# A change to a kernel

A Trainium2 kernel in raw Bass. Each change is traced through the code before it is run; then its result is given, and at the end why.

## The inputs

From the reference program:

~~~python
kernel_name = 'mk_adaln_d1_jaxref_r8_dc63f4'
~~~

The reference program's inputs, by name, type and shape:

~~~text
L0_attn_x: float32 [2, 1024, 128]
L0_attn_Wq: float32 [128, 128]
L0_attn_bq: float32 [128]
L0_attn_Wk: float32 [128, 128]
L0_attn_bk: float32 [128]
L0_attn_Wv: float32 [128, 128]
L0_attn_bv: float32 [128]
L0_attn_Wo: float32 [128, 128]
L0_attn_bo: float32 [128]
L0_ffn_router_w: float32 [128, 16]
L0_ffn_router_b: float32 [16]
L0_ffn_w1: float32 [16, 128, 256]
L0_ffn_b1: float32 [16, 256]
L0_ffn_w2: float32 [16, 256, 128]
L0_ffn_b2: float32 [16, 128]
L0_c: float32 [2, 128]
L0_wmod: float32 [128, 768]
~~~

## The kernel

This version passes the check below. Parts that the changes do not touch are left out, as marked.

~~~python
from contextlib import ExitStack
import concourse.bass as bass
from concourse import mybir
F32 = mybir.dt.float32
F32R = mybir.dt.float32r
BF16 = mybir.dt.bfloat16
ALU = mybir.AluOpType
ACT = mybir.ActivationFunctionType
AX = mybir.AxisListType
P = 128
B, T, C = 2, 1024, 128
H, D = 16, 8
E, I = 16, 256
TOPK = 4
TB = 512
NBLK = B * T // TB
NT = B * T // P
BT = TB // P
HG = 4
NG = H // HG
KT = T // P
NSTEP = NBLK * NG
VW = 32
TERMS = 6
ROWS = D * TERMS
SHIFT = 64
NSHIFT = 2
UNITS = KT * HG
MAXU = HG * BT
RING = 8
NBUF = 3
Q_ROWS = (slice(0, 5, 2), slice(1, 4, 2), slice(5, 6))
K_ROWS = (slice(3, 6), slice(0, 2), slice(2, 3))
ICH = I // P
EPS = 1e-5
LOOPS = (NSTEP - 4) // NBUF
MAX_PLAN = (2, 2, 2, 2, 2, 2, 2, 2)
SHIFT_AT = (3, 5, 6)
MAX_FROM = tuple(sum(MAX_PLAN[:k]) for k in range(KT + 1))
def block_program(nc: bass.Bass, x, wqkT, bqk, wvT, bv, woT, bo, router_w, router_b, w1, b1T, w2, b2,
                  cT, wmod, cos, sin, ident, identb, select, out):
    ctx = ExitStack()
    with ctx:
        def sb(name, shape, dt=F32):
            return ctx.enter_context(nc.sbuf_tensor(name, shape, dt))
        passing = ExitStack()
        projecting = ExitStack()
        def sbp(name, shape, dt=F32):
            return projecting.enter_context(nc.sbuf_tensor(name, shape, dt))
        def sba(name, shape, dt=F32):
            return passing.enter_context(nc.sbuf_tensor(name, shape, dt))
        def psum(name, shape, dt=F32):
            return ctx.enter_context(nc.psum_tensor(name, shape, dt))
        def sem(name):
            return ctx.enter_context(nc.semaphore(name))
        q_rows = nc.dram_tensor("q_rows", [NBLK, H * D, TERMS, TB], BF16, kind="Internal").ap()
        k_rows = nc.dram_tensor("k_rows", [B, H * D, TERMS, T], BF16, kind="Internal").ap()
        x_sb = sb("x_sb", [P, NT, C])
        xn = sb("xn", [P, NT, C])
        id_f = sb("id_f", [P, P])
        id_b = sb("id_b", [P, P], BF16)
        wqk_sb = sb("wqk_sb", [P, 4, C])
        bqk_sb = sb("bqk_sb", [P, 4])
        wv_sb = sb("wv_sb", [P, C])
        bv_sb = sb("bv_sb", [P, C])
        wo_sb = sb("wo_sb", [P, C])
        wo_g = sb("wo_g", [P, B, C])
        bo_sb = sb("bo_sb", [P, C])
        bo_g = sb("bo_g", [P, B, C])
        cT_sb = sb("cT_sb", [P, B])
        silu_e = sb("silu_e", [P, B])
        silu_d = sb("silu_d", [P, B])
        silu_r = sb("silu_r", [P, B])
        silu_c = sb("silu_c", [P, B])
        silu_w = sb("silu_w", [P, B, P])
        ones_w = sb("ones_w", [P, P])
        wmod_sb = sb("wmod_sb", [P, 6, C])
        mod = sb("mod", [P, 6, B])
        raw_a = sb("raw_a", [P, B, C])
# ... lines 80 to 89 left out
        rstd = sb("rstd", [P, NT])
        neg_max = [sb(f"neg_max{i}", [P, MAXU]) for i in range(NBUF)]
        shift_parts = [sb(f"shift_parts{i}", [P, MAXU, NSHIFT], BF16) for i in range(NBUF)]
        rden = sb("rden", [P, BT * HG])
        attn = sb("attn", [P, NT, C])
# ... lines 95 to 129 left out
        v_all = sba("v_all", [P, NT, H * D])
        Qs = [sba(f"Qs{i}", [P, HG, TB], BF16) for i in range(NBUF)]
        Ks = [sba(f"Ks{i}", [P, HG, T], BF16) for i in range(NBUF)]
        Vs = [sba(f"Vs{i}", [P, KT, HG, VW]) for i in range(NBUF)]
        ones_row = sba("ones_row", [NSHIFT, T], BF16)
        zrow = sba("zrow", [NSHIFT, HG * TB], BF16)
# ... lines 136 to 147 left out
        bank_s = [psum(f"bank_s{i}", [P, TB]) for i in range(2)]
        bank_m = [psum(f"bank_m{i}", [P, 2 * TB]) for i in range(2)]
        bank_o = psum("bank_o", [P, TB])
        bank_x = psum("bank_x", [P, TB])
        shift_psum = bank_x[:, :].bitcast(BF16)[SHIFT:SHIFT + NSHIFT, 0:TB]
        bank_w = [bank_m[0][:, 0:TB], bank_m[0][:, TB:2 * TB], bank_m[1][:, 0:TB], bank_x[:, :]]
        bank_e = [bank_s[0][:, :], bank_s[1][:, :]]
        bank_e_last = bank_e + [bank_m[1][:, TB:2 * TB]]
        bank_y = [bank_s[0][:, :], bank_s[1][:, :], bank_o[:, :], bank_x[:, :]]
        bank_h = [bank_m[0][:, 0:TB], bank_m[0][:, TB:2 * TB]]
        bank_c = [bank_m[1][:, 0:TB], bank_m[1][:, TB:2 * TB]]
        bank_r = bank_h
        in_mod = sem("in_mod")
# ... lines 161 to 191 left out
        rows_out = sem("rows_out")
        staged = [sem(f"staged{i}") for i in range(NBUF)]
        v_staged = sem("v_staged")
        max_mm = sem("max_mm")
        max_ok = sem("max_ok")
        shift_hi = sem("shift_hi")
        shift_lo = sem("shift_lo")
# ... lines 199 to 247 left out
        N_MOD = 12
        GROUPS = (range(0, NBLK - 1), range(NBLK - 1, NBLK))
        TOP_BASE = (0, 2 * (NBLK - 1) * BT + 8, 2 * NBLK * BT + 16)
        N_MODIN, N_PROJ, N_CONST, N_LATE = 2, 5, 5, 5
        N_ZEROED = 3 * NBUF + 2
        REGULAR = [(p, n) for p in range(2) for n in range(NBLK)]
        BEGINNING = [(0, n) for n in range(NBLK - 1)] + [(1, n) for n in range(NBLK - 2)] \
            + [(0, NBLK - 1), (1, NBLK - 2), (1, NBLK - 1)]
        def wait(eng, s, value):
            if isinstance(value, int) and value <= 0:
                return
            eng.wait_ge(s, value)
        N_STORES = 3 * (1 + 2)
        def by_steps(eng, first, count, body, begun=False):
            lone = range(first, first + 2) if first == 0 else range(first + count - 2, first + count)
            rest = [m for m in range(first, first + count) if m not in lone]
            if first == 0:
                for m in lone[begun:]:
                    body(m, m % NBUF)
            with eng.Fori(0, len(rest) // NBUF) as i:
                for k in range(NBUF):
                    body(i * NBUF + (rest[0] + k), (rest[0] + k) % NBUF)
            if first != 0:
                for m in lone:
                    body(m, m % NBUF)
        def stage(sp, b, m, p):
            wait(sp, score_mm, (m - NBUF + 1) * UNITS)
            heads = bass.ds((m & (NG - 1)) * (HG * D), HG * D)
            sp.dma_start(Qs[p][0:ROWS, :, :], q_rows.rearrange("n r e t -> (n r) e t")[bass.ds(m * (HG * D), HG * D), :, :]
                         .rearrange("(h d) e t -> (d e) h t", h=HG)).then_inc(staged[p], 16)
            sp.dma_start(Ks[p][0:ROWS, :, :], k_rows[b, heads, :, :]
                         .rearrange("(h d) e t -> (d e) h t", h=HG)).then_inc(staged[p], 16)
            sp.dma_start(Qs[p][SHIFT:SHIFT + NSHIFT, :, :],
                         zrow[:, :].rearrange("p (h t) -> p h t", h=HG)).then_inc(staged[p], 16)
        def load_weights(sp, e, p):
            wait(sp, w_lo_ok, (e - 1) * 2)
            sp.dma_start(w_st[p][:, 0, :],
                         w1[bass.ds(e, 1), :, :].rearrange("e c i -> (e c) i")).then_inc(w_in[p], 16)
            sp.dma_start(w_st[p][:, 1, :].rearrange("p (h c) -> p h c", h=ICH),
                         w2[bass.ds(e, 1), :, :].rearrange("e (h p) c -> p (e h) c", h=ICH)).then_inc(w_in[p], 16)
        def cut_weights(pool, e, p, nth, used):
            pool.wait_ge(w_in[p], nth * 32)
            wait(pool, y_mm, used)
            pool.tensor_tensor(bias[p][:, :], b1_sb[:, bass.ds(e * ICH, ICH)], ones_w[:, 0:ICH],
                               ALU.mult).then_inc(bias_ok, 1)
            for w in range(2):
                pool.tensor_tensor(w_hi[p][:, w, :], w_st[p][:, w, :],
                                   ones_w[:, 0:1].broadcast_to([P, I]), ALU.mult).then_inc(w_hi_ok, 1)
                pool.wait_ge(w_hi_ok, e * 2 + (w + 1))
                pool.tensor_tensor(w_lo[p][:, w, :], w_st[p][:, w, :], w_hi[p][:, w, :].bitcast(F32),
                                   ALU.subtract).then_inc(w_lo_ok, 1)
        block = ctx.enter_context(nc.Block())
        @block.sync
        def _(sp):
            x_t = x.rearrange("b (n p) c -> p (b n) c", p=P)
            sp.dma_start(x_sb[:, 0:KT, :], x_t[:, 0:KT, :]).then_inc(in_x[0], 16)
            sp.dma_start(cT_sb[:, :], cT).then_inc(in_mod, 16)
            sp.dma_start(wmod_sb[:, :, :], wmod.rearrange("k (j c) -> k j c", j=6)).then_inc(in_mod, 16)
# ... lines 306 to 311 left out
            sp.dma_start(bv_sb[:, :], bv.partition_broadcast(P)).then_inc(in_proj, 16)
            sp.dma_start(x_sb[:, KT:2 * KT, :], x_t[:, KT:2 * KT, :]).then_inc(in_x[1], 16)
            sp.dma_start(id_b[:, :], identb).then_inc(in_consts, 16)
            sp.dma_start(wo_sb[:, :], woT).then_inc(in_consts, 16)
# ... lines 316 to 319 left out
            for p in range(NBUF):
                for hh in range(HG):
                    sp.dma_start(Ks[p][SHIFT:SHIFT + NSHIFT, hh, :], ones_row[:, :]).then_inc(ones_ok, 16)
            sp.dma_start(b1_sb[:, :], b1T).then_inc(in_late, 16)
            for i in range(3):
                sp.dma_start(b2_sb[i * E:(i + 1) * E, :], b2).then_inc(in_late, 16)
            sp.dma_start(select_sb[:, :, :], select.rearrange("k (e m) -> k e m", e=E)).then_inc(in_late, 16)
            for b in range(B):
                sp.wait_ge(part_hi, 4 * (b + 1))
                sp.wait_ge(part_mid, 4 * (b + 1))
                sp.wait_ge(part_lo, 4 * (b + 1))
                for heads in ((slice(0, HG * D), slice(HG * D, H * D)) if b == 0 else (slice(0, H * D),)):
                    for part in range(3):
                        terms = len(range(TERMS)[K_ROWS[part]])
                        sp.dma_start(k_rows[b, heads, K_ROWS[part], :],
                                     k_part[heads, part, 2 * b:2 * b + 2, :].rearrange("p j t -> p (j t)")
                                     .unsqueeze(1).broadcast_to([heads.stop - heads.start, terms, T])).then_inc(rows_out, 16)
                        terms = len(range(TERMS)[Q_ROWS[part]])
                        for j in range(2):
                            sp.dma_start(q_rows[2 * b + j, heads, Q_ROWS[part], :],
                                         q_part[heads, part, 2 * b + j, :]
                                         .unsqueeze(1).broadcast_to([heads.stop - heads.start, terms, TB])).then_inc(rows_out, 16)
                    if b == 0 and heads.start == 0:
                        sp.wait_ge(rows_out, 16 * N_STORES)
                        sp.wait_ge(ones_ok, 16 * NBUF * HG)
# ... lines 345 to 358 left out
        def _(pool):
# ... lines 360 to 362 left out
            pool.memset(ones_row[:, :], 1.0).then_inc(zeroed, 1)
            pool.memset(Ks[0][:, :, :].bitcast(F32), 0.0).then_inc(zeroed, 1)
            pool.memset(Qs[0][:, :, :].bitcast(F32), 0.0).then_inc(zeroed, 1)
            pool.wait_ge(const_ok, 2)
            for b in range(B):
                pool.wait_ge(ln_eps, b + 1)
                r = slice(b * KT, (b + 1) * KT)
                pool.tensor_tensor(rstd[:, r], veps[:, r], neg_half[:, r], ALU.pow).then_inc(ln_rstd, 1)
            for p in range(1, NBUF):
                pool.memset(Ks[p][:, :, :].bitcast(F32), 0.0).then_inc(zeroed, 1)
                pool.memset(Qs[p][:, :, :].bitcast(F32), 0.0).then_inc(zeroed, 1)
            for p in range(NBUF):
                pool.memset(Vs[p][:, :, :, :], 0.0).then_inc(zeroed, 1)
# ... lines 376 to 379 left out
            def cut(n, w):
                k = 2 * n + w
                part = (q_part, k_part)[w]
                pool.wait_ge(part_hi, k + 1)
                wait(pool, part_mid, k - 1)
                wait(pool, part_lo, k - 1)
                pool.tensor_tensor(rest[:, w, :], roped[:, w, :], part[:, 0, n, :], ALU.subtract).then_inc(part_rest, 1)
                pool.wait_ge(part_rest, k + 1)
                pool.wait_ge(part_mid, k + 1)
                pool.tensor_tensor(part[:, 2, n, :], rest[:, w, :], part[:, 1, n, :], ALU.subtract).then_inc(part_lo, 1)
# ... lines 390 to 392 left out
            def stage_v(b, m, p):
                wait(pool, pv_mm, (m - NBUF + 1) * KT)
                pool.tensor_copy(Vs[p][:, :, :, 0:D],
                                 v_all[:, b * KT:(b + 1) * KT, bass.ds((m & (NG - 1)) * (HG * D), HG * D)]
                                 .rearrange("p k (h d) -> p k h d", h=HG)).then_inc(v_staged, 1)
            for b in range(B):
                pool.wait_ge(v_ok, 2 * (b + 1))
                if b == 1:
# ... lines 401 to 406 left out
                    for c in range(B):
                        r = slice(c * KT, (c + 1) * KT)
                        pool.tensor_tensor(x_sb[:, r, :], x_sb[:, r, :],
                                           bo_g[:, c, :].unsqueeze(1).broadcast_to([P, KT, C]), ALU.add).then_inc(xbias_ok, 1)
                by_steps(pool, b * 2 * NG, 2 * NG, lambda m, p, b=b: stage_v(b, m, p))
            pool.wait_ge(in_late, 16 * N_LATE)
# ... lines 413 to 422 left out
                    cut_weights(pool, pair * 2 + p, p, pair + 1, (pair * 2 + p - 1) * NBLK)
        @block.scalar
        def _(act):
            act.wait_ge(in_mod, 16 * N_MODIN)
            act.activation(silu_e[:, :], cT_sb[:, :], ACT.Exp, scale=-1.0).then_inc(silu_exp, 1)
            def modulate_h(n):
                b = n // 2
                act.wait_ge(xT_mm, n + 1)
                act.activation(hT[:, n * TB:(n + 1) * TB], bank_o[:, :], ACT.Identity,
                               bias=mod[:, 0, b:b + 1], scale=mod[:, 1, b:b + 1]).then_inc(hT_ok, 1)
            def first_parts(n):
                for w in range(2):
                    part = (q_part, k_part)[w]
                    act.wait_ge(rope_sum, 2 * n + w + 1)
                    act.copy(part[:, 0, n, :], roped[:, w, :]).then_inc(part_hi, 1)
                for w in range(2):
                    part = (q_part, k_part)[w]
                    act.wait_ge(part_rest, 2 * n + w + 1)
                    act.copy(part[:, 1, n, :], rest[:, w, :]).then_inc(part_mid, 1)
            act.wait_ge(mod_ok, 3)
            modulate_h(0)
            modulate_h(1)
            first_parts(0)
            modulate_h(2)
            modulate_h(3)
            for n in (1, 2, 3):
                first_parts(n)
            def put_shift(m, q, hh):
                act.wait_ge(shift_tr, m * HG + hh + 1)
                act.copy(Qs[q][SHIFT:SHIFT + NSHIFT, hh, :], shift_psum).then_inc(shift_ok, 1)
            def act_step(n, p, first, last):
                banks = bank_e_last if last else bank_e
                for kt in range(KT):
                    wait(act, pv_mm, n * KT + kt - 1)
                    for hh in range(HG):
                        u = kt * HG + hh
                        act.wait_ge(score_mm, n * UNITS + u + 1)
                        act.activation(prob[:, u % RING, :], banks[u % len(banks)], ACT.Exp,
                                       scale=float(D) ** -0.5).then_inc(exp_ok, 1)
                        if kt == 0 and hh == 2 and not first:
                            act.wait_ge(pv_mm, n * KT)
                            wait(act, o_tr, n - 1)
                            act.copy(oT[:, :], bank_o[:, :]).then_inc(oT_ok, 1)
                            put_shift(n, p, HG - 1)
                        if hh == 0 and kt - 1 in SHIFT_AT and not last:
                            put_shift(n + 1, (p + 1) % NBUF, SHIFT_AT.index(kt - 1))
            def out_projection(n):
                act.wait_ge(a_tr, n + 1)
                act.copy(attnT[:, n, :], bank_w[n]).then_inc(aT_ok, 1)
            def modulate_h2(n):
                b = n // 2
                act.wait_ge(x2_tr, n + 1)
                act.activation(h2f[:, n, :], bank_w[n], ACT.Identity,
                               bias=mod[:, 3, b:b + 1], scale=mod[:, 4, b:b + 1]).then_inc(h2_ok, 1)
                act.wait_ge(h2_ok, n + 1)
                act.copy(h2_hi[:, n * TB:(n + 1) * TB], h2f[:, n, :]).then_inc(h2hi_ok, 1)
            def route_exp(gi):
                r = slice(GROUPS[gi][0] * BT, (GROUPS[gi][-1] + 1) * BT)
                act.wait_ge(lmax_ok, 2 * (gi + 1))
                act.activation(ext[:, r, 0:E], shifted[:, r, :], ACT.Exp).then_inc(rexp_ok, 1)
            act.wait_ge(ext_init, 1)
            for hh in range(HG):
                put_shift(0, 0, hh)
            act_step(0, 0, True, False)
            act_step(1, 1, False, False)
            with act.Fori(0, LOOPS) as i:
                for k in range(2, 2 + NBUF):
                    act_step(i * NBUF + k, k % NBUF, False, False)
            act_step(NSTEP - 2, (NSTEP - 2) % NBUF, False, False)
            act_step(NSTEP - 1, (NSTEP - 1) % NBUF, False, True)
            route_exp(0)
            act.wait_ge(pv_mm, NSTEP * KT)
            act.wait_ge(o_tr, NSTEP - 1)
            act.copy(oT[:, :], bank_o[:, :]).then_inc(oT_ok, 1)
            def take_weights(n):
                act.wait_ge(comb_tr, n + 1)
                act.copy(combT[0:3 * E, n * TB:(n + 1) * TB],
                         bank_w[n].bitcast(BF16)[0:3 * E, 0:TB]).then_inc(combT_ok, 1)
            out_projection(NBLK - 1)
            for n in GROUPS[0]:
                take_weights(n)
            def expert_step(e, s, k, p, n):
                q = k % 2
                for c in range(ICH):
                    act.wait_ge(h_mm, s * ICH + c + 1)
                    wait(act, gc_ok, (s - 2) * ICH + c + 1)
                    if c == 0 and n == 0:
                        act.wait_ge(bias_ok, e + 1)
                    act.activation(g_sb[:, q, c, :], bank_h[c], ACT.Gelu,
# ... lines 512 to 533 left out
        def _(dve):
# ... lines 535 to 537 left out
            def statistics(b):
                dve.wait_ge(in_x[b], 16)
                for t in range(b * KT, (b + 1) * KT):
                    dve.bn_stats(stats[:, t, :], x_sb[:, t, :]).then_inc(ln_stat, 1)
                dve.wait_ge(ln_stat, (b + 1) * KT)
                for t in range(b * KT, (b + 1) * KT):
                    dve.bn_aggr(mv[:, t, :], stats[:, t, :]).then_inc(ln_mv, 1)
                dve.wait_ge(ln_mv, (b + 1) * KT)
                r = slice(b * KT, (b + 1) * KT)
                dve.tensor_scalar(veps[:, r], mv[:, r, 1], EPS, None, ALU.add).then_inc(ln_eps, 1)
            statistics(0)
# ... lines 549 to 565 left out
            def gates():
                dve.wait_ge(mod_ok, 4)
                for base, raw, s2, mg, gate in ((4, raw_a[:, :, :], sgn[:, :, :], mag[:, :, :], ga_b[:, :, :]),
                                                (8, mod[:, 5, :], gsgn[:, :], gmag[:, :], gb_c[:, :])):
                    dve.tensor_scalar(s2, raw, 0.0, 2.0, ALU.is_ge, ALU.mult).then_inc(mod_ok, 1)
                    dve.scalar_tensor_tensor(out=mg, in0=raw, scalar=-1.0, in1=raw, op0=ALU.mult, op1=ALU.max).then_inc(mod_ok, 1)
                    dve.wait_ge(mod_ok, base + 2)
                    dve.tensor_scalar(mg, mg, 0.25, None, ALU.max).then_inc(mod_ok, 1)
                    dve.wait_ge(mod_ok, base + 3)
                    dve.scalar_tensor_tensor(out=gate, in0=s2, scalar=-1.0, in1=mg, op0=ALU.add, op1=ALU.mult).then_inc(mod_ok, 1)
            def normalise(b):
                dve.wait_ge(ln_rstd, b + 1)
                for t in range(b * KT, (b + 1) * KT):
                    dve.tensor_scalar(xn[:, t, :], x_sb[:, t, :], mv[:, t, 0:1], rstd[:, t:t + 1],
                                      ALU.subtract, ALU.mult).then_inc(ln_done, 1)
            def rope(n):
                half = slice((n % 2) * TB, (n % 2 + 1) * TB)
                for w in range(2):
                    k = 2 * n + w
                    wait(dve, rope_sum, k - 1)
                    dve.wait_ge(qk_mm, 2 * k + 1)
                    dve.scalar_tensor_tensor(out=rope_a[:, w, :], in0=bank_m[w][:, 0:TB], scalar=bqk_sb[:, 2 * w:2 * w + 1],
                                             in1=cos_sb[:, half], op0=ALU.add, op1=ALU.mult).then_inc(rope_half, 1)
                    dve.wait_ge(qk_mm, 2 * k + 2)
                    dve.scalar_tensor_tensor(out=rope_b[:, w, :], in0=bank_m[w][:, TB:2 * TB],
                                             scalar=bqk_sb[:, 2 * w + 1:2 * w + 2],
                                             in1=sin_sb[:, half], op0=ALU.add, op1=ALU.mult).then_inc(rope_half, 1)
                    dve.wait_ge(rope_half, 2 * k + 2)
                    wait(dve, part_hi, k - 1)
                    wait(dve, part_rest, k - 1)
                    dve.tensor_tensor(roped[:, w, :], rope_a[:, w, :], rope_b[:, w, :], ALU.add).then_inc(rope_sum, 1)
            def value_bias(n):
                dve.wait_ge(v_mm, n + 1)
                dve.tensor_tensor(v_all[:, n * BT:(n + 1) * BT, :], bank_x[:, :].rearrange("p (t c) -> p t c", t=BT),
                                  bv_sb[:, :].unsqueeze(1).broadcast_to([P, BT, C]), ALU.add).then_inc(v_ok, 1)
# ... lines 601 to 603 left out
            dve.wait_ge(in_proj, 16 * N_PROJ)
            dve.wait_ge(in_rope, 32)
            rope(0)
            rope(1)
            value_bias(0)
            value_bias(1)
            rope(2)
            rope(3)
            value_bias(2)
            value_bias(3)
            def maxima(m, q, r):
                dve.wait_ge(max_mm, m * MAXU + r + 1)
                wait(dve, shift_lo, (m - NBUF) * HG + r // BT + 1)
                dve.tensor_reduce(neg_max[q][:, r:r + 1], bank_m[r % 2][:, :], AX.X, ALU.max,
                                  negate=True).then_inc(max_ok, 1)
                if r % BT == BT - 1:
                    hh = r // BT
                    cols = slice(hh * BT, (hh + 1) * BT)
                    dve.wait_ge(max_ok, m * MAXU + r + 1)
                    wait(dve, shift_tr, (m - NBUF) * HG + hh + 1)
                    dve.tensor_copy(shift_parts[q][:, cols, 0], neg_max[q][:, cols]).then_inc(shift_hi, 1)
                    dve.wait_ge(shift_hi, m * HG + hh + 1)
                    dve.tensor_tensor(shift_parts[q][:, cols, 1], neg_max[q][:, cols], shift_parts[q][:, cols, 0],
                                      ALU.subtract).then_inc(shift_lo, 1)
            def divide(n, where):
                dve.wait_ge(o_tr, n + 1)
                wait(dve, attn_ok, n)
                o4 = bank_x[:, :].rearrange("p (t h w) -> p t h w", t=BT, h=HG)
                dve.reciprocal(rden[:, :].rearrange("p (t h) -> p t h", t=BT), o4[:, :, :, D]).then_inc(rden_ok, 1)
                dve.wait_ge(rden_ok, n + 1)
                dve.tensor_tensor(where, o4[:, :, :, 0:D],
                                  rden[:, :].rearrange("p (t h) -> p t h", t=BT).unsqueeze(3).broadcast_to([P, BT, HG, D]),
                                  ALU.mult).then_inc(attn_ok, 1)
            attn_g = attn[:, :, :].rearrange("p (n t) c -> p n t c", n=NBLK)
            def attn_at(n):
                return attn_g[:, bass.ds((n & (NSTEP - NG)) >> 2, 1), :, bass.ds((n & (NG - 1)) * (HG * D), HG * D)]\
                    .rearrange("p n t (h d) -> p (n t) h d", h=HG)
            def dve_step(n, p, first):
                for r in range(MAXU):
                    maxima(n + 1, (p + 1) % NBUF, r)
                    if r == 4 and not first:
                        divide(n - 1, attn_at(n - 1))
            def residual(gi):
                tiles = range(GROUPS[gi][0] * BT, (GROUPS[gi][-1] + 1) * BT)
                for n in GROUPS[gi]:
                    dve.wait_ge(wo_mm, n + 1)
                    dve.wait_ge(xbias_ok, B)
                    b = slice(n * BT, (n + 1) * BT)
                    dve.tensor_tensor(x1[:, b, :], bank_w[n].rearrange("p (t c) -> p t c", t=BT), x_sb[:, b, :],
                                      ALU.add).then_inc(x1_ok, 1)
                for n in GROUPS[gi]:
                    dve.wait_ge(x1_ok, n + 1)
                    for t in range(n * BT, (n + 1) * BT):
                        dve.bn_stats(stats[:, t, :], x1[:, t, :]).then_inc(st2, 1)
                for t in tiles:
                    dve.wait_ge(st2, t + 1)
                    dve.bn_aggr(mv[:, t, :], stats[:, t, :]).then_inc(mv2, 1)
                r = slice(tiles[0], tiles[-1] + 1)
                dve.wait_ge(mv2, tiles[-1] + 1)
                dve.tensor_scalar(veps[:, r], mv[:, r, 1], EPS, None, ALU.add).then_inc(eps2, 1)
            def normalise2(gi):
                dve.wait_ge(rstd2, gi + 1)
                for t in range(GROUPS[gi][0] * BT, (GROUPS[gi][-1] + 1) * BT):
                    dve.tensor_scalar(xn[:, t, :], x1[:, t, :], mv[:, t, 0:1], rstd[:, t:t + 1],
                                      ALU.subtract, ALU.mult).then_inc(xn2, 1)
            def low_half(n):
                dve.wait_ge(h2hi_ok, n + 1)
                cols = slice(n * TB, (n + 1) * TB)
                dve.tensor_tensor(h2_lo[:, cols], h2f[:, n, :], h2_hi[:, cols].bitcast(F32), ALU.subtract).then_inc(h2lo_ok, 1)
            def route(gi):
                tiles = range(GROUPS[gi][0] * BT, (GROUPS[gi][-1] + 1) * BT)
                count = len(tiles)
                r = slice(tiles[0], tiles[-1] + 1)
                for n in GROUPS[gi]:
                    b = slice(n * BT, (n + 1) * BT)
                    dve.wait_ge(route_mm, n + 1)
                    dve.wait_ge(in_consts, 16 * N_CONST)
                    dve.tensor_tensor(logit[:, b, :], bank_w[n][:, 0:BT * E].rearrange("p (t e) -> p t e", t=BT),
                                      rb_sb[:, :].unsqueeze(1).broadcast_to([P, BT, E]), ALU.add).then_inc(logit_ok, 1)
                dve.wait_ge(logit_ok, GROUPS[gi][-1] + 1)
                dve.tensor_reduce(neg_lmax[:, r], logit[:, r, :], AX.X, ALU.max, negate=True).then_inc(lmax_ok, 1)
                dve.wait_ge(lmax_ok, 2 * gi + 1)
                dve.tensor_tensor(shifted[:, r, :], logit[:, r, :],
                                  neg_lmax[:, r].unsqueeze(2).broadcast_to([P, count, E]), ALU.add).then_inc(lmax_ok, 1)
            def choose(gi):
                tiles = range(GROUPS[gi][0] * BT, (GROUPS[gi][-1] + 1) * BT)
                count, r, base = len(tiles), slice(tiles[0], tiles[-1] + 1), TOP_BASE[gi]
                dve.wait_ge(rexp_ok, gi + 1)
                for t in tiles:
                    dve.max(top8[:, t, :], ext[:, t, :]).then_inc(top_ok, 1)
                dve.wait_ge(top_ok, base + count)
                dve.memset(top8[:, r, TOPK:8], -1.0).then_inc(top_ok, 1)
                dve.wait_ge(top_ok, base + count + 1)
                for t in tiles:
                    dve.match_replace(marked[:, t, :], top8[:, t, :], ext[:, t, :], -2.0).then_inc(top_ok, 1)
            def weigh(gi):
                tiles = range(GROUPS[gi][0] * BT, (GROUPS[gi][-1] + 1) * BT)
                count, r, base = len(tiles), slice(tiles[0], tiles[-1] + 1), TOP_BASE[gi]
                dve.wait_ge(top_ok, base + 2 * count + 1)
                dve.scalar_tensor_tensor(out=chosen[:, r, :], in0=marked[:, r, 0:E], scalar=-2.0, in1=ext[:, r, 0:E],
# ... lines 704 to 718 left out
                dve.tensor_tensor(comb_parts[:, r, 2, :], comb_r[:, r, :], comb_parts[:, r, 1, :], ALU.subtract).then_inc(top_ok, 1)
            for r in range(MAXU):
                maxima(0, 0, r)
            dve_step(0, 0, True)
            dve_step(1, 1, False)
            gates()
# ... lines 725 to 792 left out
        def _(pe):
            pe.wait_ge(in_mod, 16 * N_MODIN)
            pe.wait_ge(silu_step, 3)
            for j in range(6):
                mm = pe.matmul(bank_s[0][:, j * B:(j + 1) * B], wmod_sb[:, j, :], silu_c[:, :], start=True, stop=True)
            mm.then_inc(mod_mm, 1)
            pe.wait_ge(silu_wide, B)
            for b in range(B):
                mm = pe.matmul(bank_s[1][:, b * C:(b + 1) * C], silu_w[:, b, :], wmod_sb[:, 2, :], start=True, stop=True)
            mm.then_inc(mod_mm, 1)
            def transpose_x(n):
                pe.wait_ge(ln_done, (n + 1) * BT)
                wait(pe, hT_ok, n)
                for t in range(BT):
                    mm = pe.transpose(bank_o[:, t * P:(t + 1) * P], xn[:, n * BT + t, :], id_f[:, :])
                mm.then_inc(xT_mm, 1)
            def project(n):
                cols = slice(n * TB, (n + 1) * TB)
                pe.wait_ge(hT_ok, n + 1)
                for w in range(2):
                    for j in range(2):
                        wait(pe, rope_half, 4 * (n - 1) + 2 * w + j + 1)
                        pe.matmul(bank_m[w][:, j * TB:(j + 1) * TB], wqk_sb[:, 2 * w + j, :], hT[:, cols],
                                  start=True, stop=True).then_inc(qk_mm, 1)
            def project_v(n):
                wait(pe, v_ok, n)
                for t in range(BT):
                    tok = n * TB + t * P
                    mm = pe.matmul(bank_x[:, t * C:(t + 1) * C], hT[:, tok:tok + P], wv_sb[:, :], start=True, stop=True)
                mm.then_inc(v_mm, 1)
            pe.wait_ge(in_proj, 16 * N_PROJ)
            transpose_x(0)
            transpose_x(1)
            project(0)
            project(1)
            transpose_x(2)
            transpose_x(3)
            project_v(0)
            project_v(1)
            project(2)
            project(3)
            project_v(2)
            project_v(3)
            def max_unit(m, q, r):
                hh, t = r // BT, r % BT
                wait(pe, max_ok, m * MAXU + r - 1)
                for half in range(2):
                    mm = pe.matmul(bank_m[r % 2][:, half * TB:(half + 1) * TB], Qs[q][:, hh, t * P:(t + 1) * P],
                                   Ks[q][:, hh, half * TB:(half + 1) * TB], start=True, stop=True)
                mm.then_inc(max_mm, 1)
            def turn_shift(m, q, hh):
                pe.wait_ge(shift_lo, m * HG + hh + 1)
                wait(pe, shift_ok, m * HG + hh)
                for t in range(BT):
                    mm = pe.transpose(shift_psum[:, t * P:(t + 1) * P], shift_parts[q][:, hh * BT + t, :], id_b[:, :])
                mm.then_inc(shift_tr, 1)
            def scores(n, p, kt, hh, last):
                u = kt * HG + hh
                banks = bank_e_last if last else bank_e
                if last and u == len(bank_e):
                    pe.wait_ge(max_ok, NSTEP * MAXU)
                else:
                    back = len(bank_e) if u < len(bank_e) else len(banks)
                    wait(pe, exp_ok, n * UNITS + (u + 1 - back))
                if kt == 0:
                    pe.wait_ge(shift_ok, n * HG + hh + 1)
                pe.matmul(banks[u % len(banks)], Ks[p][:, hh, kt * P:(kt + 1) * P], Qs[p][:, hh, :],
                          start=True, stop=True).then_inc(score_mm, 1)
            def products(n, p, kt):
                pe.wait_ge(exp_ok, n * UNITS + (kt + 1) * HG)
                if kt == 0:
                    pe.wait_ge(v_staged, n + 1)
                    wait(pe, oT_ok, n)
                for hh in range(HG):
                    mm = pe.matmul(bank_o[hh * VW:(hh + 1) * VW, :], Vs[p][:, kt, hh, :],
                                   prob[:, (kt * HG + hh) % RING, :], start=(kt == 0), stop=(kt == KT - 1))
                mm.then_inc(pv_mm, 1)
            def turn_sums(n):
                pe.wait_ge(oT_ok, n + 1)
                wait(pe, attn_ok, n)
                for t in range(BT):
                    mm = pe.transpose(bank_x[:, t * P:(t + 1) * P], oT[:, t * P:(t + 1) * P], id_f[:, :])
                mm.then_inc(o_tr, 1)
            def turn_attention(n):
                for t in range(BT):
                    mm = pe.transpose(bank_w[n][:, t * P:(t + 1) * P], attn[:, n * BT + t, :], id_f[:, :])
                mm.then_inc(a_tr, 1)
            def out_product(n):
                pe.wait_ge(gate_ok, 2 * B)
                pe.wait_ge(aT_ok, n + 1)
                for t in range(BT):
                    mm = pe.matmul(bank_w[n][:, t * C:(t + 1) * C], attnT[:, n, t * P:(t + 1) * P], wo_g[:, n // 2, :],
                                   start=True, stop=True)
                mm.then_inc(wo_mm, 1)
            def turn_normalised(n):
                pe.wait_ge(xn2, (n + 1) * BT)
                for t in range(BT):
                    mm = pe.transpose(bank_w[n][:, t * P:(t + 1) * P], xn[:, n * BT + t, :], id_f[:, :])
                mm.then_inc(x2_tr, 1)
            def router(n):
                pe.wait_ge(h2_ok, n + 1)
                for t in range(BT):
                    mm = pe.matmul(bank_w[n][:, t * E:(t + 1) * E], h2f[:, n, t * P:(t + 1) * P], rw_sb[:, :],
                                   start=True, stop=True)
                mm.then_inc(route_mm, 1)
            def turn_weights(n):
                pe.wait_ge(top_ok, TOP_BASE[1 if n in GROUPS[0] else 2])
                for t in range(BT):
                    mm = pe.transpose(bank_w[n].bitcast(BF16)[0:3 * E, t * P:(t + 1) * P],
                                      comb_parts[:, n * BT + t, :, :].rearrange("p a e -> p (a e)"), id_b[:, :])
                mm.then_inc(comb_tr, 1)
            def pe_step(n, p, turn, first, last):
                m, q = n + 1, (p + 1) % NBUF
                for kt in range(KT):
                    units = [] if last else list(range(MAX_FROM[kt], MAX_FROM[kt + 1]))
                    scores(n, p, kt, 0, last)
                    scores(n, p, kt, 1, last)
                    if kt == 0 and not last:
                        pe.wait_ge(staged[q], (turn + 1) * 48)
                    if len(units) > 1:
                        max_unit(m, q, units.pop(0))
                    scores(n, p, kt, 2, last)
                    if last and kt > 0:
                        scores(n, p, kt, 3, last)
                    if kt > 0:
                        products(n, p, kt - 1)
                    elif not first:
                        products(n - 1, (p - 1) % NBUF, KT - 1)
                        turn_shift(n, p, HG - 1)
                    if len(units) > 1:
                        max_unit(m, q, units.pop(0))
                    if kt == 0 or not last:
                        scores(n, p, kt, 3, last)
                    for r in units:
                        max_unit(m, q, r)
                    if kt == 1 and not first:
                        turn_sums(n - 1)
                    if kt in SHIFT_AT and not last:
                        if kt == SHIFT_AT[0]:
                            wait(pe, attn_ok, n)
                        turn_shift(m, q, SHIFT_AT.index(kt))
                    if last and kt == 0:
                        for b in GROUPS[0]:
                            turn_attention(b)
                    if last and kt == 1:
                        for b in GROUPS[0]:
                            out_product(b)
                    if last and kt == 7:
                        for b in GROUPS[0]:
                            router(b)
                    if last and kt == 5:
                        for b in GROUPS[0]:
                            turn_normalised(b)
            pe.wait_ge(rope_half, 4 * NBLK)
            pe.wait_ge(v_ok, NBLK)
            pe.wait_ge(hT_ok, NBLK)
            pe.wait_ge(mod_ok, 4)
            pe.wait_ge(in_consts, 16 * N_CONST)
            pe.wait_ge(staged[0], 48)
            for r in range(MAXU):
                max_unit(0, 0, r)
                if r % BT == BT - 1 and r > BT:
                    turn_shift(0, 0, r // BT - 1)
            turn_shift(0, 0, HG - 1)
            pe_step(0, 0, 0, True, False)
            pe_step(1, 1, 0, False, False)
            with pe.Fori(0, LOOPS) as i:
                for k in range(2, 2 + NBUF):
                    pe_step(i * NBUF + k, k % NBUF, i + (k + 1) // NBUF, False, False)
            pe_step(NSTEP - 2, (NSTEP - 2) % NBUF, (NSTEP - 1) // NBUF, False, False)
            pe_step(NSTEP - 1, (NSTEP - 1) % NBUF, None, False, True)
            products(NSTEP - 1, (NSTEP - 1) % NBUF, KT - 1)
            turn_sums(NSTEP - 1)
            pe.wait_ge(attn_ok, NSTEP)
            turn_attention(NBLK - 1)
            out_product(NBLK - 1)
            for n in GROUPS[0]:
                turn_weights(n)
            def add_bias(n):
                pe.wait_ge(combT_ok, n + 1)
                for i in range(3):
                    pe.matmul(bank_y[n], b2_parts[:, i, :], combT[:, n * TB:(n + 1) * TB], start=False, stop=False,
                              skip_group_check=True)
            def expert_hidden(e, s, k, p, n):
                q = k % 2
                cols = slice(n * TB, (n + 1) * TB)
                if n == 0:
                    pe.wait_ge(w_lo_ok, e * 2 + 1)
                wait(pe, gc_ok, (s - 1) * ICH)
                pe.matmul(bank_c[q], select_sb[:, bass.ds(e, 1), :].rearrange("k e m -> k (e m)"), combT[:, cols],
                          start=True, stop=True).then_inc(cb_mm, 1)
                for c in range(ICH):
                    part = slice(c * P, (c + 1) * P)
                    wait(pe, gelu_ok, (s - 1) * ICH + c + 1)
                    pe.matmul(bank_h[c], w_hi[p][:, 0, part], h2_hi[:, cols], start=True, stop=False)
                    pe.matmul(bank_h[c], w_hi[p][:, 0, part], h2_lo[:, cols], start=False, stop=False)
                    pe.matmul(bank_h[c], w_lo[p][:, 0, part], h2_hi[:, cols], start=False, stop=True).then_inc(h_mm, 1)
            def expert_sum(e, s, k, p, n, begin=False):
                q = k % 2
                if n == 0:
                    pe.wait_ge(w_lo_ok, e * 2 + 2)
                for c in range(ICH):
                    part = slice(c * C, (c + 1) * C)
                    pe.wait_ge(ghi_ok, s * ICH + c + 1)
                    pe.matmul(bank_y[n], w_hi[p][:, 1, part], g_hi[:, q, c, :], start=(begin and c == 0), stop=False, skip_group_check=True)
                    pe.matmul(bank_y[n], w_lo[p][:, 1, part], g_hi[:, q, c, :], start=False, stop=False, skip_group_check=True)
                    pe.wait_ge(glo_ok, s * ICH + c + 1)
                    mm = pe.matmul(bank_y[n], w_hi[p][:, 1, part], g_lo[:, q, c, :], start=False, stop=True, skip_group_check=True)
                mm.then_inc(y_mm, 1)
            LAST = 2 * NBLK - 1
            pe.wait_ge(h2lo_ok, NBLK - 1)
# ... lines 1004 to 1021 left out
            with pe.Fori(1, E // 2) as i:
                for k in range(-1, LAST):
                    p, n = REGULAR[k + 1]
                    expert_hidden(i * 2 + p, i * 2 * NBLK + k + 1, k + 1, p, n)
                    p, n = REGULAR[k]
                    expert_sum(i * 2 + (p if k >= 0 else -1), i * 2 * NBLK + k, k % (2 * NBLK), p, n)
            expert_sum(E - 1, E * NBLK - 1, LAST, 1, NBLK - 1)
            for n in range(NBLK):
                pe.wait_ge(yT_ok, n + 1)
                wait(pe, out_ok, n - 1)
                for t in range(BT):
                    mm = pe.transpose(bank_r[n % 2][:, t * P:(t + 1) * P], yT[:, n % 2, t * P:(t + 1) * P], id_f[:, :])
                mm.then_inc(y_tr, 1)
def kernel(L0_attn_x, L0_attn_Wq, L0_attn_bq, L0_attn_Wk, L0_attn_bk, L0_attn_Wv, L0_attn_bv, L0_attn_Wo, L0_attn_bo,
           L0_ffn_router_w, L0_ffn_router_b, L0_ffn_w1, L0_ffn_b1, L0_ffn_w2, L0_ffn_b2, L0_c, L0_wmod):
# ... lines 1037 to 1043 left out
    cos = np.tile(np.cos(angle).T, (2 * H, 1)).astype(f32)
    sin = np.tile(np.concatenate([-np.sin(angle).T, np.sin(angle).T]), (H, 1)).astype(f32)
# ... lines 1046 to 1075 left out
    for name, a in arrays.items():
        a = np.ascontiguousarray(a)
        feeds[f"in_{name}"] = a
        args.append(nc.dram_tensor(f"in_{name}", a.shape, mybir.dt.from_np(a.dtype), kind="ExternalInput").ap())
    args.append(nc.dram_tensor("out_dram", (B, T, C), F32, kind="ExternalOutput").ap())
# ... lines 1081 to 1084 left out
~~~

## The check

Each version is built for the chip and then run in the instruction-level simulator with its race detector on. The run must end, and the outputs must be finite and agree with the reference within bounds. A version can fail by a data race, a semaphore race, a deadlock, NaN or inf, wrong values, a read of memory that it has not written, or a refusal by the build. The simulator fills memory that was never written with NaN and refuses most reads of bytes that still belong to an earlier tile.

## Change 1, to the kernel above

~~~diff
--- before.py
+++ after.py
@@ -34,9 +34,7 @@
 ICH = I // P
 EPS = 1e-5
 LOOPS = (NSTEP - 4) // NBUF
-MAX_PLAN = (2, 2, 2, 2, 2, 2, 2, 2)
-SHIFT_AT = (3, 5, 6)
-MAX_FROM = tuple(sum(MAX_PLAN[:k]) for k in range(KT + 1))
+SHIFT_AT = (3,5,6)
 def block_program(nc: bass.Bass, x, wqkT, bqk, wvT, bv, woT, bo, router_w, router_b, w1, b1T, w2, b2,
                   cT, wmod, cos, sin, ident, identb, select, out):
     ctx = ExitStack()
@@ -460,10 +458,10 @@
                         act.activation(prob[:, u % RING, :], banks[u % len(banks)], ACT.Exp,
                                        scale=float(D) ** -0.5).then_inc(exp_ok, 1)
                         if kt == 0 and hh == 2 and not first:
+                            put_shift(n, p, HG - 1)
                             act.wait_ge(pv_mm, n * KT)
                             wait(act, o_tr, n - 1)
                             act.copy(oT[:, :], bank_o[:, :]).then_inc(oT_ok, 1)
-                            put_shift(n, p, HG - 1)
                         if hh == 0 and kt - 1 in SHIFT_AT and not last:
                             put_shift(n + 1, (p + 1) % NBUF, SHIFT_AT.index(kt - 1))
             def out_projection(n):
@@ -641,7 +639,7 @@
             def dve_step(n, p, first):
                 for r in range(MAXU):
                     maxima(n + 1, (p + 1) % NBUF, r)
-                    if r == 4 and not first:
+                    if r == 3 and not first:
                         divide(n - 1, attn_at(n - 1))
             def residual(gi):
                 tiles = range(GROUPS[gi][0] * BT, (GROUPS[gi][-1] + 1) * BT)
@@ -833,13 +831,14 @@
             project(3)
             project_v(2)
             project_v(3)
-            def max_unit(m, q, r):
+            def max_half(m, q, r, half):
                 hh, t = r // BT, r % BT
-                wait(pe, max_ok, m * MAXU + r - 1)
-                for half in range(2):
-                    mm = pe.matmul(bank_m[r % 2][:, half * TB:(half + 1) * TB], Qs[q][:, hh, t * P:(t + 1) * P],
-                                   Ks[q][:, hh, half * TB:(half + 1) * TB], start=True, stop=True)
-                mm.then_inc(max_mm, 1)
+                if half == 0:
+                    wait(pe, max_ok, m * MAXU + r - 1)
+                mm = pe.matmul(bank_m[r % 2][:, half * TB:(half + 1) * TB], Qs[q][:, hh, t * P:(t + 1) * P],
+                               Ks[q][:, hh, half * TB:(half + 1) * TB], start=True, stop=True)
+                if half == 1:
+                    mm.then_inc(max_mm, 1)
             def turn_shift(m, q, hh):
                 pe.wait_ge(shift_lo, m * HG + hh + 1)
                 wait(pe, shift_ok, m * HG + hh)
@@ -904,13 +903,16 @@
             def pe_step(n, p, turn, first, last):
                 m, q = n + 1, (p + 1) % NBUF
                 for kt in range(KT):
-                    units = [] if last else list(range(MAX_FROM[kt], MAX_FROM[kt + 1]))
                     scores(n, p, kt, 0, last)
+                    if not last:
+                        if kt == 0:
+                            pe.wait_ge(staged[q], (turn + 1) * 48)
+                            max_half(m, q, 0, 0)
+                        max_half(m, q, 2 * kt, 1)
+                        max_half(m, q, 2 * kt + 1, 0)
                     scores(n, p, kt, 1, last)
-                    if kt == 0 and not last:
-                        pe.wait_ge(staged[q], (turn + 1) * 48)
-                    if len(units) > 1:
-                        max_unit(m, q, units.pop(0))
+                    if not last:
+                        max_half(m, q, 2 * kt + 1, 1)
                     scores(n, p, kt, 2, last)
                     if last and kt > 0:
                         scores(n, p, kt, 3, last)
@@ -919,12 +921,10 @@
                     elif not first:
                         products(n - 1, (p - 1) % NBUF, KT - 1)
                         turn_shift(n, p, HG - 1)
-                    if len(units) > 1:
-                        max_unit(m, q, units.pop(0))
                     if kt == 0 or not last:
                         scores(n, p, kt, 3, last)
-                    for r in units:
-                        max_unit(m, q, r)
+                    if not last and kt + 1 < KT:
+                        max_half(m, q, 2 * kt + 2, 0)
                     if kt == 1 and not first:
                         turn_sums(n - 1)
                     if kt in SHIFT_AT and not last:
@@ -950,7 +950,8 @@
             pe.wait_ge(in_consts, 16 * N_CONST)
             pe.wait_ge(staged[0], 48)
             for r in range(MAXU):
-                max_unit(0, 0, r)
+                max_half(0, 0, r, 0)
+                max_half(0, 0, r, 1)
                 if r % BT == BT - 1 and r > BT:
                     turn_shift(0, 0, r // BT - 1)
             turn_shift(0, 0, HG - 1)
~~~

### Trace

1. The diff by hunk.
 - Constants: `MAX_PLAN` and `MAX_FROM` go. `SHIFT_AT` keeps the values 3, 5, 6.
 - `act_step`: `put_shift(n, p, HG - 1)` moves ahead of the `pv_mm`/`o_tr` waits and the `oT` copy. It touches bank_x, `Qs`, `shift_tr`, `shift_ok`, `oT_ok`.
 - `dve_step`: `divide` moves from after r=4 to after r=3. It touches bank_x, `rden`, `attn`, `o_tr`, `attn_ok`.
 - `max_unit` becomes `max_half`. It touches `bank_m[r % 2]`, `max_ok`, `max_mm`.
 - `pe_step`: halves are spread between scores, and the `staged[q]` wait moves before score 1.
 - Prologue: two halves per r.

2. Are the halves complete and in order?
 - kt=0 issues (0,0), (0,1), (1,0), (1,1), (2,0).
 - kt=1 issues (2,1), (3,0), (3,1), (4,0).
 - kt=3 issues (6,1), (7,0), (7,1), (8,0).
 - kt=7 issues (14,1), (15,0), (15,1), and `kt + 1 < KT` stops (16,0).

 That makes 32 halves and 16 `max_mm` increments, each on half 1. `maxima` waits `m * MAXU + r + 1`, so the counts agree with MAXU=16.

3. Can half 0 of r be unfinished when half 1 signals? Scores or turns may now lie between them. The Trainium skill's TensorE page states that matmuls start and complete in program order, so the increment on half 1 covers half 0. Each half is 512 fp32 columns, one 2 KiB bank, with `start=True, stop=True`. Nothing interleaved writes bank_m in a non-last step: scores go to bank_s, products to bank_o, turns to bank_x. No open accumulation is cleared.

4. Can a half overwrite data the Vector engine still reads? Half 0 of r waits for `max_ok` at m*16+r-1, meaning unit r-2 in the same bank pair is reduced. Half 1 follows on the same queue and adds no new hazard. For r=0 the wait is m*16-1, which is unit 14 of the previous step; for r=1 it is m*16, unit 15. Both cover the right parity. In the prologue, r=0 and r=1 give values <= 0 and are skipped; the earlier rope reads are covered by `pe.wait_ge(rope_half, 4 * NBLK)`.

5. Does the earlier `staged[q]` wait still precede every read of `Qs[q]`? It stands before `max_half(m, q, 0, 0)`, the first read. Could it block for ever before score 1? `stage` for m=n+1 waits `score_mm` at (n-1)*32, which is all scores through step n-2. For n=2 that is 32, step 0's scores. It does not need step n, so the wait can be met.

6. `max_half(m, q, 1, 0)` now blocks before score 1 until `max_ok` reaches m*16, unit 15 of the previous step. That unit's (15,1) was issued at kt=7 of the previous step. The reduction also needs old `shift_lo` counts, from step m-3. Nothing in it needs score 1 of the present step.

7. Does `divide` after r=3 close a cycle? In step n the DVE finishes unit 3 and the head 0 shift parts, then waits `o_tr` at n, given by `turn_sums(n - 1)` at kt=1. Ahead of that the PE issues (4,0), which waits m*16+3: units 0, 1 and 2 reduced. No half before `turn_sums` needs unit 4. At kt=2, (5,0) needs m*16+4, unit 3, also before `divide`. (6,0) needs m*16+5, unit 4, after `divide`, whose input was issued at kt=1. The order is consistent.

8. Do the remaining turns have their maxima? At kt=3 `turn_shift(m, q, 0)` needs units 0 to 3; the PE has issued through (7,1). At kt=5 head 1 needs unit 7, and (11,1) is out. At kt=6 head 2 needs unit 11, and (13,1) is out. Head 3 is turned in the next step's kt=0, after (15,1). Each `shift_lo` wait is reachable.

9. The moved `put_shift`. In step n, ACT after exponential u=2 waits `shift_tr` at n*4+4. The PE gives it at kt=0 after `products(n - 1, ..., KT - 1)` and `turn_shift(n, p, HG - 1)`.
 - Does that `turn_shift` need the `oT` copy that ACT has not made? It waits `shift_lo` at n*4+4 and `shift_ok` at n*4+3.
 - The first comes from unit 15 of step n-1, behind `divide(n - 2)`, which needs `o_tr` n-1 and hence `oT_ok` n-1, made in ACT's preceding step.
 - The second comes from ACT at kt=7 of step n-1.
 - The product waits `exp_ok` at n*32, already made; its `oT_ok` wait applies only at kt=0.

 No cycle. The copy of bank_o comes later but still ahead of `products(n, p, 0)`, which waits `oT_ok` at n.

10. bank_x carries `shift_psum` and the turned sums. Can `turn_sums(n - 1)` overwrite `shift_psum` while ACT reads it? `scores(n, p, 0, 3, last)` sits before it in the queue and waits `shift_ok` at n*4+4, so the read is finished. Can `turn_shift(m, q, 0)` destroy sums being divided? At `SHIFT_AT[0]` the PE waits `attn_ok` at n, which means `divide(n - 1)` has completed. `turn_shift(n, p, HG - 1)` stands after that same wait in the previous step and before new sums. ACT and DVE reads of bank_x are separated by the same chain.

11. Could ACT write the shift into `Qs` rows 64:66 while the maxima still read zeros there? Head hh is written only after `shift_tr`, which follows `shift_lo`, which follows all four reductions of that head. Splitting the units leaves head 3 finished at (15,1), before the put in the next step.

12. Ends. Step 0 (`first`) has no divide, and all four puts come from the prologue. The loop covers 2 to 13 with LOOPS=4. Step 14 makes maxima for 15. Step 15 has `last` true: no halves, and `scores` at u=2 waits `max_ok` at 256 before bank_m[1] is used. `turn_attention` follows that score, so bank_m is free. In step 15 `turn_shift(15, p, 3)` and its put both still run.

13. The DVE's last `divide` and the loop call lie in left-out lines; the printed diff does not alter them. No printed use of `max_unit`, `MAX_PLAN` or `MAX_FROM` remains. Operands and dtypes are the old ones, and no tensor is added.

14. Weighing. The riskiest access is the earlier bank_x divide together with the reordered shift copy. It is closed by `wait(pe, attn_ok, n)` at kt=3 and by the `shift_ok` wait in `scores` for head 3. No cycle or uncovered access was found, so the forecast is that the version passes.

Verdict before the run: it passes the check (chance of passing: 93 in 100).

### Result

The version passed the check.

## Why change 1 passed

A near version deadlocked:

~~~text
DeadlockException: Deadlock detected!
simulate(): machine quiescent with 39 timeline(s) still parked — deadlock:
  core 0 I-2115: parked on SemWait { wait: SyncWait { sync_type: semaphore, id: 138, ant_name: Some("max_mm"), wait_mode: sem_ge_imm, wait_value: Some(35), wait_reg: None }, receive_overhead_ns: 7 }
  core 0 I-3565: parked on SemWait { wait: SyncWait { sync_type: semaphore, id: 143, ant_name: Some("shift_ok"), wait_mode: sem_ge_imm, wait_value: Some(7), wait_reg: None }, receive_overhead_ns: 29 }
[cut]
~~~

From that version to this one:

~~~diff
--- before.py
+++ after.py
@@ -35,5 +35,5 @@
 EPS = 1e-5
 LOOPS = (NSTEP - 4) // NBUF
-SHIFT_AT = (3,5,7)
+SHIFT_AT = (3,5,6)
 def block_program(nc: bass.Bass, x, wqkT, bqk, wvT, bv, woT, bo, router_w, router_b, w1, b1T, w2, b2,
                   cT, wmod, cos, sin, ident, identb, select, out):
@@ -640,5 +640,5 @@
                 for r in range(MAXU):
                     maxima(n + 1, (p + 1) % NBUF, r)
-                    if r == 4 and not first:
+                    if r == 3 and not first:
                         divide(n - 1, attn_at(n - 1))
             def residual(gi):
~~~

The easiest place to break is the pairing of head turns on the PE with copies on ACT. The PE turns a head `if kt in SHIFT_AT`; ACT copies it one trip later, under `if hh == 0 and kt - 1 in SHIFT_AT and not last`. With KT = 8, `kt - 1` reaches at most 6, so `SHIFT_AT = (3,5,6)` gives every turn its `put_shift`, the last at kt=7.

The near version had `(3,5,7)`. Its PE could turn head 2 at kt=7, but ACT would need kt=8, so that copy was never issued. Four prologue copies plus heads 0 and 1 for step 1 leave `shift_ok` at 6. The message parks a wait at 7, which fits `pe.wait_ge(shift_ok, n * HG + hh + 1)` with n=1, hh=2, the third score. By then the PE had issued only units 0 and 1 for m=2, so `max_mm` stood at 34. The other parked wait, 35, is `maxima` for m=2, r=2, and is a consequence. The message prints no engine, so matching the waits to these lines is likely, though both counts fit.

The rule comes from the code: each `shift_ok` value needs a copy that ACT really issues. Values 3, 5, 6 also stand in the kernel before the change.

The trace in hindsight. The forecast was right. Step 9 decided it: `turn_shift` needs `shift_ok` at n*4+3, and "The second comes from ACT at kt=7 of step n-1". That is the copy the near version never issued. Step 8 checked only the PE side of the three turns, and step 14 named the bank_x order as the riskiest place instead.

Step 6 is false in "old `shift_lo` counts, from step m-3". Unit 15 there belongs to m-1, so its wait is (m-1-3)*4+4, the counts of m-4; the conclusion stands. Step 13 rested on left-out lines for the last `divide` and the DVE loop call. The pass settles for the simulator the doubts on the early `staged[q]` wait and the moved `put_shift`; a chip run is not run.

To carry over. When a schedule tuple is used on one engine as `kt in SHIFT_AT` and on another as `kt - 1 in SHIFT_AT`, check that every entry yields a trip on both sides, and count the semaphore at the first wait that needs the last entry.
